# A change to a kernel

A Trainium2 kernel in raw Bass. Each change is traced through the code before it is run; then its result is given, and at the end why.

## The inputs

From the reference program:

~~~python
kernel_name = 'mk_seq_postln_d1_jaxref_r8_7ab0b0'
_drawn_inputs = setup_inputs
def setup_inputs(seed: int=0):
    np.random.seed(seed)
    _w = jnp.asarray
    def _L0_attn_setup():
        import jax, jax.numpy as jnp
        import numpy as np
        import math
        HIDDEN = 128
        HEADS = 16
        HEAD = HIDDEN // HEADS
        B, N = (2, 256)
        NEG_INF = -10000.0
        key = jax.random.key(seed)
        k1, k2, k3, k4, k5 = jax.random.split(key, 5)
        s = 1.0 / math.sqrt(HIDDEN)
        return {'encodings': jax.random.normal(k1, (B, N, HIDDEN), dtype=jnp.float32), 'attn_w': jax.random.uniform(k2, (3 * HIDDEN, HIDDEN), minval=-s, maxval=s, dtype=jnp.float32), 'attn_b': jax.random.uniform(k3, (3 * HIDDEN,), minval=-s, maxval=s, dtype=jnp.float32), 'out_w': jax.random.uniform(k4, (HIDDEN, HIDDEN), minval=-s, maxval=s, dtype=jnp.float32), 'out_b': jax.random.uniform(k5, (HIDDEN,), minval=-s, maxval=s, dtype=jnp.float32)}
    _L0_attn_in = _L0_attn_setup()
    def _L0_ffn_setup():
        import jax, jax.numpy as jnp
        import numpy as np
        INT8_MAX = 127.0
        def _absmax_scale(x, axes):
            amax = jnp.max(jnp.abs(x), axis=axes, keepdims=True)
            return jnp.maximum(amax, 1e-12) / INT8_MAX
        key = jax.random.key(seed)
        k1, k2 = jax.random.split(key)
        lhs = jax.random.normal(k1, (4, 1024, 128), dtype=jnp.float32)
        rhs = jax.random.normal(k2, (128, 128), dtype=jnp.float32)
        return {'lhs': lhs, 'rhs': rhs}
    _L0_ffn_in = _L0_ffn_setup()
    _d = {'L0_attn_encodings': _L0_attn_in['encodings'], 'L0_attn_attn_w': _L0_attn_in['attn_w'], 'L0_attn_attn_b': _L0_attn_in['attn_b'], 'L0_attn_out_w': _L0_attn_in['out_w'], 'L0_attn_out_b': _L0_attn_in['out_b'], 'L0_ffn_rhs': _L0_ffn_in['rhs']}
    _x0 = _d['L0_attn_encodings']
    _d['L0_attn_encodings'] = jax.random.normal(jax.random.fold_in(jax.random.key(seed), 1), (16, 256, 128), dtype=_x0.dtype)
    del _x0
    return _d
def setup_inputs(seed=0):
    import zlib
    import numpy as np
    out = dict(_drawn_inputs(seed))
    spreads = {}
    factors = {}
    for name, (base, spread) in spreads.items():
        noise = np.random.default_rng([zlib.crc32(name.encode()), seed]).standard_normal(out[name].shape)
        drawn = base * np.exp(spread * noise) if base else spread * noise
        out[name] = jnp.asarray(drawn.astype(out[name].dtype))
    for name, factor in factors.items():
        out[name] = (out[name] * factor).astype(out[name].dtype)
    return out
~~~

## The kernel

This version passes the check below. Parts that the changes do not touch are left out, as marked.

~~~python
import concourse.bass as bass
from concourse import mybir
from contextlib import ExitStack
F32 = mybir.dt.float32
BF16 = mybir.dt.bfloat16
ACT = mybir.ActivationFunctionType
ALU = mybir.AluOpType
AX = mybir.AxisListType
NBATCH, TOK, DIM = 16, 256, 128
HEADS, HD = 16, 8
PAIRS = HEADS // 2
TILES = TOK // 128
KB = 64
PARTS = 3
PRODUCTS = ((0, 0), (2, 0), (0, 1), (0, 2), (1, 0), (1, 1))
NPROD, ROWS = len(PRODUCTS), 2 * HD
FIRST_LOADS, READS, WRITES = 3 * NPROD, NPROD, 2 * PARTS
K_PLANE = ROWS * PAIRS * 2 * TOK
LAST_ROW, SHIFT_ROW = NPROD * ROWS, 124
DEPTH = SHIFT_ROW + 4
FIRST_WARM, SECOND_WARM = 4, 8
QK_RING, XT_RING, RING = 4, 4, 3
SCALE = float(HD) ** -0.5
MASKED = -1e30
MAGIC = 12582912.0
INT8_MAX = 127.0
EPS = 1e-5
FULL, ENDS, THIRD = 0, 1, 2
UNITS = [(kind, 4 * g + o) for g in range(2) for kind, o in ((FULL, 0), (FULL, 2), (ENDS, 0), (ENDS, 2), (THIRD, 0))]
NU = len(UNITS)
LEAD = 6
def pieces(u):
    kind, p0 = UNITS[u]
    if kind == FULL:
        return [(p0 + j, 0, TOK * j) for j in range(2)]
    if kind == ENDS:
        return [(p0 + j, blk, TOK * j + at) for j in range(2) for blk, at in ((1, 0), (3, 3 * KB))]
    return [(p0 + j, 2, 2 * KB * j) for j in range(4)]
PV_GROUPS = [(u, u + 1) for u in range(0, NU, 2)]
NPV = len(PV_GROUPS)
PV_OF_UNIT = {u: n for n, us in enumerate(PV_GROUPS) for u in us}
ACT_BANKS, DVE_BANKS = 4, 3
ACT_EXTRAS = {1: [("v", 1), ("zq", -3)], 3: [("q", 4)], 5: [("k", 4)], 7: [("heads", -1)]}
DVE_EXTRAS = {4: [("ffn", -3)], 5: [("pv", -1), ("shift", 1)], 9: [("out", -1)]}
def real(b):
    return 0 <= b < NBATCH
def every_phase():
    return range(-4, NBATCH + 3)
def phases(phase, before={}):
    for b in every_phase():
        if b in before:
            before[b]()
        phase(b)
def max_unit(b, u):
    ahead, unit = divmod(u + LEAD, NU)
    return b + 1 + ahead, unit
def ring_places(unit_of, extras):
    names = []
    for b in every_phase():
        for u in range(NU):
            names.append(unit_of(b, u))
            names += [(what, b + ahead) for what, ahead in extras.get(u, ())]
    return {name: place for place, name in enumerate(n for n in names if real(n[1]))}
ACT_AT = ring_places(lambda b, u: ("exp", b, u), ACT_EXTRAS)
DVE_AT = ring_places(lambda b, u: ("max", *max_unit(b, u)), DVE_EXTRAS)
def build_program(nc, x, xt, wqkv_t, bqkv, wo_t, bo, rhs_t, out):
    ctx = ExitStack()
    with ctx:
        def sb(name, shape, dt=F32):
            return ctx.enter_context(nc.sbuf_tensor(name, shape, dt))
        def ps(name, shape, dt=F32):
            return ctx.enter_context(nc.psum_tensor(name, shape, dt))
        def sem(name):
            return ctx.enter_context(nc.semaphore(name))
# ... lines 75 to 94 left out
        warm = sb("warm", [128, 512], BF16)
        table_taken = sb("table_taken", [128, 1])
        shift_on = sb("shift_on", [128, 2, TOK], BF16)
# ... lines 98 to 100 left out
        qk_rest = sb("qk_rest", [128, 2, TOK])
        qk_parts = [sb(f"qk_parts{i}", [128, PARTS, 2, TOK], BF16) for i in range(2)]
        part = [[qk_parts[i][:, n, :, :] for n in range(PARTS)] for i in range(2)]
        q_move = [sb(f"q_move{i}", [128, PAIRS, TOK], BF16) for i in range(QK_RING)]
        k_stat = [sb(f"k_stat{i}", [128, PAIRS, 2, TOK], BF16) for i in range(QK_RING)]
        v_stat = [sb(f"v_stat{i}", [128, 4, PAIRS, 32]) for i in range(RING)]
        part_max = sb("part_max", [128, 3, PAIRS, 10])
# ... lines 108 to 112 left out
        heads = sb("heads", [128, TILES, DIM])
# ... lines 114 to 123 left out
        stats = [sb(f"stats{n}", [128, TILES, 6]) for n in range(2)]
        moments = [sb(f"moments{n}", [128, TILES, 2]) for n in range(2)]
        rstd = [sb(f"rstd{n}", [128, 3, TILES]) for n in range(2)]
        q_image = [nc.dram_tensor(f"q_image{i}", (PARTS, ROWS, PAIRS * TOK), BF16, kind="Internal").ap()
                   for i in range(QK_RING)]
        k_image = [nc.dram_tensor(f"k_image{i}", (PARTS * K_PLANE + 2 * TOK,), BF16, kind="Internal").ap()
                   for i in range(QK_RING)]
# ... lines 131 to 137 left out
        pool_setup = sem("pool_setup")
        dve_setup = sem("dve_setup")
        pe_setup = sem("pe_setup")
        rows_set = sem("rows_set")
# ... lines 142 to 145 left out
        k0_cast = sem("k0_cast")
        first_loaded = sem("first_loaded")
        warm_zeroed = sem("warm_zeroed")
        warmed = sem("warmed")
        ones_loaded = sem("ones_loaded")
        rows_copied = [sem(f"rows_copied{i}") for i in range(QK_RING)]
        x_loaded = [sem(f"x_loaded{i}") for i in range(RING)]
        xt_loaded = [sem(f"xt_loaded{i}") for i in range(XT_RING)]
        image_written = [sem(f"image_written{i}") for i in range(QK_RING)]
        image_zeroed = [sem(f"image_zeroed{i}") for i in range(QK_RING)]
        qk_loaded = [sem(f"qk_loaded{i}") for i in range(QK_RING)]
# ... lines 157 to 159 left out
        act_emptied = sem("act_emptied")
# ... lines 161 to 163 left out
        def signal(name, n=1):
            s = sem(name)
            per[name] = n
            return name, s
# ... lines 168 to 172 left out
        qk_split = sem("qk_split")
# ... lines 174 to 183 left out
        o_made = signal("o_made", 2)
        def wait(eng, sig, b, n=None):
            if real(b):
                eng.wait_ge(sig[1], per[sig[0]] * b + (per[sig[0]] if n is None else n))
        def wait_ring(eng, sems, b, each, n=1):
            if real(b):
                eng.wait_ge(sems[b % len(sems)], 16 * (each * (b // len(sems)) + n))
        def split_of(b):
            return first_split if b == 0 else qk_split
        def wait_split(eng, b, n):
            if real(b):
                eng.wait_ge(split_of(b), n + 4 * max(b - 1, 0))
        def wait_written(eng, b):
            if real(b) and b > 0:
                eng.wait_ge(image_written[b % QK_RING], 16 * WRITES * (b // QK_RING + (b % QK_RING > 0)))
        def wait_loaded(eng, b):
            if b == 0:
                eng.wait_ge(first_loaded, 16 * FIRST_LOADS)
            elif real(b):
                eng.wait_ge(qk_loaded[b % QK_RING], 16 * READS * (b // QK_RING + (b % QK_RING > 0)))
        def place_first(eng, product, heads):
            q_part, k_part = PRODUCTS[product]
            row = ROWS * product
            if heads is None:
                eng.dma_start(q_move[0][row:row + ROWS, :, :], qk_parts[0][:, q_part, 0, :]).then_inc(first_loaded, 16)
                return
            for s in heads:
                eng.dma_start(k_stat[0][row + HD * s:row + HD * s + HD, :, s, :],
                              qk_parts[0][64 * s:64 * s + 64, k_part, 1, :]).then_inc(first_loaded, 16)
        def wait_place(eng, semaphore, at, name):
            if real(name[1]):
                eng.wait_ge(semaphore, at[name] + 1)
        POOL_FIRST = 13
        DVE_SETUP = 10
        block = ctx.enter_context(nc.Block())
        @block.sync
        def _(sp):
            def zero_image(i):
                whole = k_image[i][0:PARTS * K_PLANE].rearrange("(r a q) -> r a q", r=128, q=512)
                sp.dma_start(whole, warm[:, :].unsqueeze(1).to_broadcast([128, PARTS * K_PLANE // (128 * 512), 512])).then_inc(image_zeroed[i], 16)
            sp.dma_start(xt_in[0][:, :], xt[0]).then_inc(xt_loaded[0], 16)
            sp.dma_start(bias[:, :], bqkv.rearrange("(p x) w -> x p w", p=PAIRS)).then_inc(bias_in, 16)
            sp.dma_start(xt_in[1][:, :], xt[1]).then_inc(xt_loaded[1], 16)
            sp.wait_ge(warm_zeroed, 1)
            zero_image(1)
            sp.dma_start(wo[:, :], wo_t).then_inc(wo_in, 16)
            sp.dma_start(bo_all[:, :], bo.rearrange("(a n) -> a n", a=1).to_broadcast([128, DIM])).then_inc(wo_in, 16)
            sp.dma_start(bias_in_order[:, :], bqkv).then_inc(bias2_in, 16)
            sp.dma_start(rhst[:, :], rhs_t).then_inc(rhs_in, 16)
            for b in range(2, XT_RING):
                sp.dma_start(xt_in[b][:, :], xt[b]).then_inc(xt_loaded[b], 16)
            def load_xt(b):
                if not real(b) or b < XT_RING:
                    return
                wait_place(sp, act_emptied, ACT_AT, ("v", b - XT_RING))
                sp.dma_start(xt_in[b % XT_RING][:, :], xt[b]).then_inc(xt_loaded[b % XT_RING], 16)
            def load_x(b):
                if not real(b):
                    return
                wait(sp, xb_made, b - RING)
                sp.dma_start(x_in[b % RING][:, :, :],
                             x[b].rearrange("(t p) d -> p t d", p=128)).then_inc(x_loaded[b % RING], 16)
            def write_image(b, n):
                if not real(b) or b == 0:
                    return
                if n == 0:
                    wait_split(sp, b, 1)
                    wait_loaded(sp, b - QK_RING)
                    if b <= QK_RING:
                        sp.wait_ge(image_zeroed[b % QK_RING], 16)
                else:
                    wait_split(sp, b, 2 + n)
                k = k_image[b % QK_RING][n * K_PLANE:(n + 1) * K_PLANE + 2 * TOK].rearrange("(s e) -> s e", s=2)
                k = k[:, 0:K_PLANE // 2].rearrange("s (x q) -> s x q", q=2 * TOK)[:, :, 0:TOK]
                sp.dma_start(q_image[b % QK_RING][n].rearrange("x (p q) -> (x p) q", p=PAIRS),
                             qk_parts[b % 2][:, n, 0, :]).then_inc(image_written[b % QK_RING], 16)
                sp.dma_start(k, qk_parts[b % 2][:, n, 1, :]).then_inc(image_written[b % QK_RING], 16)
            def two_of(planes, parts):
                a, b = parts
                if a == b:
                    return planes[a].unsqueeze(0).to_broadcast([2, ROWS, planes.shape[-1]])
                return planes[a:b + 1:b - a]
            def read_image(b):
                if not real(b) or b == 0:
                    return
                wait_written(sp, b)
                wait_place(sp, act_filled, ACT_AT, ("exp", b - QK_RING, NU - 1))
                slot = b % QK_RING
                k = k_image[slot][0:PARTS * K_PLANE].rearrange("(n x q) -> n x q", n=PARTS, x=ROWS)
                for product in range(0, NPROD, 2):
                    rows = slice(ROWS * product, ROWS * (product + 2))
                    q_two, k_two = zip(*PRODUCTS[product:product + 2])
                    sp.dma_start(q_move[slot][rows, :, :], two_of(q_image[slot], q_two)).then_inc(qk_loaded[slot], 16)
                    sp.dma_start(k_stat[slot][rows, :, :, :], two_of(k, k_two)).then_inc(qk_loaded[slot], 16)
            def load_shift(b):
                if not real(b):
                    return
                wait_place(sp, dve_emptied, DVE_AT, ("shift", b))
                wait_place(sp, act_filled, ACT_AT, ("exp", b - QK_RING, NU - 1))
                for part in range(2):
                    row = SHIFT_ROW + 2 * part
                    sp.dma_start(q_move[b % QK_RING][row:row + 2, :, :].rearrange("s p (c q) -> s (p c) q", q=32),
                                 shift[:, part, :]).then_inc(shift_loaded, 16)
            def store(b):
                if not real(b):
                    return
                wait(sp, o_made, b)
                sp.dma_start(out[b].rearrange("(t p) d -> p t d", p=128), o[:, :, :]).then_inc(stored, 16)
            def set_shift_rows():
                sp.wait_ge(pool_setup, POOL_FIRST)
                sp.wait_ge(rows_set, 1)
                sp.dma_start(k_stat[0][SHIFT_ROW:DEPTH, :, :, :],
                             shift_on[SHIFT_ROW:DEPTH, :, :].unsqueeze(1).to_broadcast([4, PAIRS, 2, TOK])).then_inc(ones_loaded, 16)
            def copy_rows(i):
                if i == 1:
                    sp.wait_ge(ones_loaded, 16)
                sp.dma_start(q_move[i][LAST_ROW:SHIFT_ROW, :, :], q_move[0][LAST_ROW:SHIFT_ROW, :, :]).then_inc(rows_copied[i], 16)
                sp.dma_start(k_stat[i][LAST_ROW:DEPTH, :, :, :], k_stat[0][LAST_ROW:DEPTH, :, :, :]).then_inc(rows_copied[i], 16)
            def place_first_queries():
                sp.wait_ge(pool_setup, 1)
                sp.wait_ge(q0_cast, 1)
                for product in (0, 2, 3):
                    place_first(sp, product, None)
                wait_split(sp, 0, 3)
                for product in (4, 5):
                    place_first(sp, product, None)
                wait_split(sp, 0, 4)
                place_first(sp, 1, None)
                sp.wait_ge(rows_set, 1)
                place_first(sp, 3, range(2))
            def phase(b):
                if b == -3:
                    place_first_queries()
                    set_shift_rows()
                    zero_image(2)
                    zero_image(3)
                if b == -1:
                    load_shift(0)
                write_image(b + 3, 2)
                load_xt(b + 5)
                read_image(b + 3)
                if b in (-2, -1, 0):
                    copy_rows(b + 3)
                if b >= 0:
                    load_shift(b + 1)
                load_x(b)
                write_image(b + 4, 0)
                write_image(b + 4, 1)
                if b == -1:
                    zero_image(0)
                store(b - 3)
# ... lines 335 to 337 left out
        def _(pool):
            done = [0]
            def step(ins):
                done[0] += 1
                ins.then_inc(pool_setup, 1)
                pool.wait_ge(pool_setup, done[0])
            step(pool.memset(q_move[0][:, :, :].bitcast(F32), 0.0))
            step(pool.memset(ident[:, :], 0.0))
            step(pool.memset(identb[:, :], 0.0))
            step(pool.memset(causal[:, :], MASKED))
# ... lines 348 to 357 left out
            for row in (SHIFT_ROW, SHIFT_ROW + 2):
                step(pool.affine_select(out=shift_on[:, :, :], in_=shift_on[:, :, :], compare_op=ALU.not_equal, fill=1.0,
                                        base=-row, pattern=[[-1, 2], [0, TOK]], channel_multiplier=1))
            assert done[0] == POOL_FIRST, done[0]
            def split(b, last):
                if not real(b) or b == 0:
                    return
                first, second, third = part[b % 2]
                if not last:
                    wait_place(pool, act_emptied, ACT_AT, ("k", b))
                    wait_written(pool, b - 2)
                    if b == 2:
                        wait_loaded(pool, 0)
                    pool.tensor_copy(first, qk_f[:, :, :]).then_inc(split_of(b), 1)
                    wait_split(pool, b, 1)
                    wait_split(pool, b - 1, 4)
                    pool.tensor_tensor(qk_rest[:, :, :], qk_f[:, :, :], first,
                                       ALU.subtract).then_inc(split_of(b), 1)
                else:
                    wait_split(pool, b, 3)
                    pool.tensor_tensor(third, qk_rest[:, :, :], second,
                                       ALU.subtract).then_inc(split_of(b), 1)
            def add_bias(b):
                if not real(b):
                    return
                wait_ring(pool, x_loaded, b, 1)
                wait_place(pool, dve_emptied, DVE_AT, ("out", b - 1))
                pool.tensor_tensor(xb[:, :, :], x_in[b % RING][:, :, :],
                                   bo_sum[:, :].unsqueeze(1).to_broadcast([128, TILES, DIM]),
                                   ALU.add).then_inc(xb_made[1], 1)
            def norm_factors(b, n, have, made):
                if not real(b):
                    return
                t, m = rstd[n], moments[n]
                wait(pool, have, b)
                pool.tensor_scalar(t[:, 0, :], m[:, :, 1], EPS, 1.0, ALU.add, ALU.mult).then_inc(made[1], 1)
                wait(pool, made, b, 1)
                pool.tensor_tensor(t[:, 0, :], t[:, 0, :], minus_half[:, :], ALU.pow).then_inc(made[1], 1)
                wait(pool, made, b, 2)
                pool.tensor_tensor(t[:, 1, :], m[:, :, 0], t[:, 0, :], ALU.mult).then_inc(made[1], 1)
                wait(pool, made, b, 3)
                pool.tensor_scalar(t[:, 1, :], t[:, 1, :], -1.0, 0.0, ALU.mult, ALU.add).then_inc(made[1], 1)
            def add_residual(b):
                if not real(b):
                    return
                wait_place(pool, dve_emptied, DVE_AT, ("ffn", b))
                wait(pool, o_made, b - 1)
                pool.tensor_tensor(r[:, :, :], ffn[:, :, :], z[b % RING][:, :, :], ALU.add).then_inc(r_made[1], 1)
            def norm2(b):
                if not real(b):
                    return
                wait(pool, rstd2_made, b)
                if real(b - 1):
                    pool.wait_ge(stored, 16 * b)
                for t in range(TILES):
                    pool.tensor_scalar(o[:, t, :], r[:, t, :], rstd[1][:, 0, t:t + 1], rstd[1][:, 1, t:t + 1],
                                       ALU.mult, ALU.add).then_inc(o_made[1], 1)
            def sum_stands():
                pool.wait_ge(dve_setup, DVE_SETUP)
            def phase(b):
                split(b + 3, True)
                norm_factors(b - 2, 0, y_stats, rstd_made)
                add_bias(b - 1)
                add_residual(b - 3)
                split(b + 4, False)
                norm_factors(b - 3, 1, r_stats, rstd2_made)
                norm2(b - 3)
            phases(phase, {1: sum_stands})
        @block.scalar
        def _(act):
            def exponentials(b, u):
                if not real(b):
                    return
                at = ACT_AT["exp", b, u]
                wait(act, pv_done, b - 1, PV_OF_UNIT[u] + 1)
                act.wait_ge(act_filled, at + 1)
                act.activation(probs[u][:, :], act_bank[at % ACT_BANKS][:, :], ACT.Exp,
                               scale=SCALE).then_inc(act_emptied, 1)
            def qk_from_psum(b, w):
# ... lines 437 to 443 left out
                if w == 1:
                    src, dst = src.rearrange("c (b k) -> c b k", b=4), dst.rearrange("c (k b) -> c b k", b=4)
                act.activation(dst, src, ACT.Identity, bias=bias[:, w:w + 1]).then_inc(act_emptied, 1)
            def v_from_psum(b):
                if not real(b):
# ... lines 449 to 457 left out
            def pv_from_psum(b):
                if not real(b):
                    return
                wait(act, pv_done, b)
                wait_place(act, dve_filled, DVE_AT, ("pv", b - 1))
                act.activation(heads_t[:, :, :], pv_bank[:, :, :], ACT.Copy).then_inc(pv_out[1], 1)
            def heads_from_psum(b):
                if not real(b):
                    return
                at = ACT_AT["heads", b]
                wait_place(act, dve_filled, DVE_AT, ("out", b - 1))
                act.wait_ge(act_filled, at + 1)
                act.activation(heads_d[:, :], act_bank[at % ACT_BANKS][:, 0:TOK], ACT.Copy).then_inc(act_emptied, 1)
# ... lines 471 to 478 left out
            def round_z(b):
                if not real(b):
                    return
                wait(act, zscale_made, b)
                wait_place(act, act_filled, ACT_AT, ("zq", b - 1))
                for t in range(TILES):
                    act.activation(zq[:, t, :], z[b % RING][:, t, :], ACT.Copy, bias=MAGIC,
                                   scale=zscale[:, 2, t:t + 1]).then_inc(zq_made[1], 1)
# ... lines 487 to 492 left out
                act.activation(zq_t[:, :], act_bank[at % ACT_BANKS][:, 0:TOK], ACT.Copy,
                               bias=-MAGIC).then_inc(act_emptied, 1)
            def zeros(out, cols):
                src = warm[:, :].bitcast(F32).unsqueeze(1).to_broadcast([128, cols // 256, 256])
                return act.activation(out.rearrange("r (a c) -> r a c", c=256), src, ACT.Copy)
            def first_qk():
                at = ACT_AT["q", 0]
                act.wait_ge(act_filled, at + 1)
                q = act_bank[at % ACT_BANKS][:, 0:TOK]
                act.activation(part[0][0][:, 0, :], q, ACT.Identity, bias=bias[:, 0:1]).then_inc(q0_cast, 1)
                act.activation(qk_f[:, 0, :], q, ACT.Identity, bias=bias[:, 0:1]).then_inc(act_emptied, 1)
                act.wait_ge(rows_set, 1)
                act.wait_ge(k0_cast, 1)
                for product in (0, 1, 4):
                    place_first(act, product, range(2))
                wait_split(act, 0, 3)
                for product in (2, 5):
                    place_first(act, product, range(2))
                wait_split(act, 0, 1)
                zeros(v_stat[0][:, :, :, :].rearrange("r b p i -> r (b p i)"), 1024).then_inc(act_emptied, 1)
            def later_rows():
                for i in range(1, RING):
                    last = zeros(v_stat[i][:, :, :, :].rearrange("r b p i -> r (b p i)"), 1024)
                last.then_inc(act_setup, 1)
                act.wait_ge(act_setup, 1)
                for i in range(RING):
                    for s in range(2):
                        half = slice(64 * s, 64 * s + 64)
                        at = 16 * s + HD
                        act.activation(v_stat[i][half, :, :, at:at + 1],
                                       warm[half, 0:32].rearrange("r (b p i) -> r b p i", b=4, i=1), ACT.Copy, bias=1.0)
            act.dma_start(wqkv[:, :, :], wqkv_t).then_inc(w_in, 16)
            act.wait_ge(warm_zeroed, 1)
            act.activation(table_taken[:, :], warm[:, 0:1], ACT.Exp).then_inc(warmed, 1)
            act.wait_ge(w_in, 16)
            act.activation(wqk[:, 0, :].rearrange("c (x p) -> c x p", p=PAIRS),
                           wqkv[:, 0, :].rearrange("c (p x) -> c x p", p=PAIRS), ACT.Copy).then_inc(wqk_ordered, 1)
            act.wait_ge(bias_in, 16)
            first_qk()
            def phase(b):
                for u in range(NU):
                    exponentials(b, u)
                    if u == 1:
                        pv_from_psum(b - 1)
                        v_from_psum(b + 1)
                        zq_from_psum(b - 3)
                    if u == 3 and b > -4:
                        qk_from_psum(b + 4, 0)
                    if u == 4:
                        norm1(b - 2)
                    if u == 5 and b > -4:
                        qk_from_psum(b + 4, 1)
                    if u == 7:
                        heads_from_psum(b - 1)
                    if u == 8:
                        round_z(b - 2)
            phases(phase, {-1: later_rows})
        @block.vector
        def _(dve):
            def step(ins, n):
                ins.then_inc(dve_setup, 1)
                dve.wait_ge(dve_setup, n)
            dve.memset(warm[:, :].bitcast(F32), 0.0).then_inc(warm_zeroed, 1)
            dve.memset(k_stat[0][:, :, :, :].bitcast(F32), 0.0).then_inc(rows_set, 1)
            dve.memset(part_max[:, :, :, :], MASKED).then_inc(rows_set, 1)
            dve.wait_ge(rows_set, 2)
            dve.wait_ge(w_in, 16)
            dve.tensor_copy(wqk[:, 1, :].rearrange("c (x p) -> c x p", p=PAIRS),
                            wqkv[:, 1, :].rearrange("c (p x) -> c x p", p=PAIRS)).then_inc(wqk_ordered, 1)
            def rhs_scales():
                dve.wait_ge(pool_setup, 10)
                dve.wait_ge(bias2_in, 16)
                step(dve.tensor_scalar(bv_all[:, :], ones[:, :], bias_in_order[:, 2:3], None, ALU.mult), 1)
# ... lines 566 to 569 left out
            def set_up():
                step(dve.tensor_scalar(rhs_int[:, :], rhst[:, :], rcol[:, 2:3], MAGIC, ALU.mult, ALU.add), 5)
                step(dve.tensor_scalar(rhs_tq[:, :], rhs_int[:, :], MAGIC, None, ALU.subtract), 6)
                step(dve.tensor_scalar(rhs_diag[:, :], ident[:, :], rcol[:, 1:2], None, ALU.mult), 7)
            def set_up_sums():
                dve.wait_ge(pe_setup, 2)
                dve.wait_ge(wo_in, 32)
                step(dve.tensor_tensor(bo_sum[:, :], pv_bank[:, 0, 0:DIM], bo_all[:, :], ALU.add), 8)
                step(dve.tensor_copy(rhs_scale[:, :], pv_bank[:, 0, DIM:2 * DIM]), 9)
                dve.wait_ge(pe_setup, 3)
                dve.tensor_copy(rhs_q[:, :], pv_bank[:, 1, 0:64].bitcast(BF16)).then_inc(dve_setup, 1)
# ... lines 581 to 603 left out
            def second_part(b):
                if real(b):
                    wait_split(dve, b, 2)
                    dve.tensor_copy(part[b % 2][1], qk_rest[:, :, :]).then_inc(split_of(b), 1)
# ... lines 608 to 697 left out
            def phase(b):
                if b == -3:
                    second_part(1)
                for u in range(NU):
                    maxima(*max_unit(b, u))
                    if u == 1:
                        first_sum(b - 2, 2)
                    if u == 3:
                        join_maxima(b + 1)
                    if u == 4:
                        scale_ffn(b - 3)
                    if u == 5:
                        normalise(b - 1, 0)
                        make_shift(b + 1, 0)
                        normalise(b - 1, 1)
                        make_shift(b + 1, 1)
                        make_shift(b + 1, 2)
                        if b == -1:
                            rhs_scales()
                            set_up()
                    if u == 6:
                        scales(b - 2, 0)
                        second_stats(b - 3, 0)
                    if u == 7:
                        scales(b - 2, 1)
                        second_stats(b - 3, 1)
                        scales(b - 2, 2)
                    if u == 8 and b > -3:
                        second_part(b + 4)
                    if u == 9:
                        first_sum(b - 1, 0)
                        first_sum(b - 1, 1)
                        if b == -1:
                            set_up_sums()
            def split_first():
                at = ACT_AT["k", 0]
                dve.wait_ge(bias_in, 16)
                dve.wait_ge(act_filled, at + 1)
                k = act_bank[at % ACT_BANKS][:, 0:TOK].rearrange("c (b k) -> c b k", b=4)
                k_first = part[0][0][:, 1, :].rearrange("c (k b) -> c b k", b=4)
                k_rest = qk_rest[:, 1, :].rearrange("c (k b) -> c b k", b=4)
                dve.tensor_scalar(k_first, k, bias[:, 1:2], None, ALU.add).then_inc(k0_cast, 1)
                dve.wait_ge(k0_cast, 1)
                dve.scalar_tensor_tensor(out=k_rest, in0=k, scalar=bias[:, 1:2], in1=k_first, op0=ALU.add,
                                         op1=ALU.subtract).then_inc(first_split, 1)
                wait_place(dve, act_emptied, ACT_AT, ("q", 0))
                dve.tensor_tensor(qk_rest[:, 0, :], qk_f[:, 0, :], part[0][0][:, 0, :],
                                  ALU.subtract).then_inc(first_split, 1)
                second_part(0)
                wait_split(dve, 0, 3)
                dve.tensor_tensor(part[0][2], qk_rest[:, :, :], part[0][1],
                                  ALU.subtract).then_inc(first_split, 1)
            split_first()
            phases(phase)
        @block.tensor
        def _(pe):
            def act_ring(name):
                at = ACT_AT[name]
                if at >= ACT_BANKS:
                    pe.wait_ge(act_emptied, at + 1 - ACT_BANKS)
                return act_bank[at % ACT_BANKS]
            def dve_ring(name):
                at = DVE_AT[name]
                if at >= DVE_BANKS:
                    pe.wait_ge(dve_emptied, at + 1 - DVE_BANKS)
                return dve_bank[at % DVE_BANKS]
            def scores(b, u, bank, rows):
                kind, p0 = UNITS[u]
                for p, blk, at in pieces(u):
                    keys = k_stat[b % QK_RING][0:rows, p, :, :].rearrange("r s (k b) -> r (s k) b", b=4)[:, :, blk]
                    pe.matmul(bank[:, at:at + TOK - blk * KB], keys, q_move[b % QK_RING][0:rows, p, blk * KB:TOK],
                              start=(at == 0), stop=False, skip_group_check=True)
                columns = bank[:, :].rearrange("k (p n q) -> k p n q", p=2, q=KB)[:, :, 0:(1, 4, 4)[kind]:(1, 3, 2)[kind], :]
                return pe.matmul(columns, identb[:, :],
                                 causal[:, :].unsqueeze(1).unsqueeze(1).to_broadcast([128, 2, 1 if kind == FULL else 2, KB]),
                                 start=False, stop=True, skip_group_check=True)
            def scores_for_max(b, u):
                if not real(b):
                    return
                if u == 0:
                    if b == 0:
                        pe.wait_ge(pool_setup, 10)
                    wait_loaded(pe, b)
                    if 0 < b < QK_RING:
                        pe.wait_ge(rows_copied[b], 32)
                scores(b, u, dve_ring(("max", b, u)), SHIFT_ROW).then_inc(dve_filled, 1)
            def scores_for_exp(b, u):
                if not real(b):
                    return
                if u == 0:
                    if b == 0:
                        warm_up(SECOND_WARM)
                        pe.wait_ge(ones_loaded, 16)
                    pe.wait_ge(shift_loaded, 32 * (b + 1))
                scores(b, u, act_ring(("exp", b, u)), DEPTH).then_inc(act_filled, 1)
            def pv(b, n):
                if not real(b):
                    return
                us = PV_GROUPS[n]
                if n == 0:
                    wait(pe, pv_out, b - 1)
                    wait_place(pe, act_emptied, ACT_AT, ("v", b))
                wait_place(pe, act_emptied, ACT_AT, ("exp", b, us[-1]))
                for u in us:
                    for p, blk, at in pieces(u):
                        col = 32 * (p % 4)
                        last = pe.matmul(pv_bank[col:col + 32, p // 4, blk * KB:TOK], v_stat[b % RING][:, blk, p, :],
                                         probs[u][:, at:at + TOK - blk * KB], start=(n == 0), stop=(blk == 2),
                                         skip_group_check=True)
                last.then_inc(pv_done[1], 1)
            def turn_maxima(b):
                if not real(b):
# ... lines 810 to 887 left out
            def warm_up(n):
                pe.wait_ge(warm_zeroed, 1)
                for _ in range(n):
                    last = pe.matmul(pv_bank[:, :, :], warm[:, 0:128], warm[:, :], start=True, stop=True)
                last.then_inc(warmed, 1)
            def phase(b):
                if b < -1:
                    project_qk(b + 4, 0)
                    project_qk(b + 4, 1)
                for u in range(NU):
                    scores_for_max(*max_unit(b, u))
                    scores_for_exp(b, u)
                    if u == 1:
                        pv(b - 1, 4)
                        project_v(b + 1)
                        turn_zq(b - 3)
                    if u == 3:
                        if b >= -1:
                            project_qk(b + 4, 0)
                        pv(b, 0)
                    if u == 4:
                        feed_forward(b - 3)
                    if u == 5:
                        turn_pv(b - 1)
                        turn_maxima(b + 1)
                        if b >= -1:
                            project_qk(b + 4, 1)
                        pv(b, 1)
                        if b == NBATCH:
                            warm_up(4)
                    if u == 7:
                        turn_heads(b - 1)
                        pv(b, 2)
                        if b == NBATCH:
                            warm_up(2)
                    if u == 9:
                        if b == -1:
                            setup()
                        project_out(b - 1)
                        pv(b, 3)
# ... lines 928 to 931 left out
def kernel(L0_attn_encodings, L0_attn_attn_w, L0_attn_attn_b, L0_attn_out_w, L0_attn_out_b, L0_ffn_rhs):
# ... lines 933 to 948 left out
    args = [nc.dram_tensor(n, a.shape, mybir.dt.from_np(a.dtype), kind="ExternalInput").ap() for n, a in arrays.items()]
    out = nc.dram_tensor("out_dram", (NBATCH, TOK, DIM), F32, kind="ExternalOutput").ap()
# ... lines 951 to 954 left out
~~~

## The check

Each version is built for the chip and then run in the instruction-level simulator with its race detector on. The run must end, and the outputs must be finite and agree with the reference within bounds. A version can fail by a data race, a semaphore race, a deadlock, NaN or inf, wrong values, a read of memory that it has not written, or a refusal by the build. The simulator fills memory that was never written with NaN and refuses most reads of bytes that still belong to an earlier tile.

## Change 1, to the kernel above

~~~diff
--- before.py
+++ after.py
@@ -14,11 +14,13 @@
 PARTS = 3
 PRODUCTS = ((0, 0), (2, 0), (0, 1), (0, 2), (1, 0), (1, 1))
 NPROD, ROWS = len(PRODUCTS), 2 * HD
-FIRST_LOADS, READS, WRITES = 3 * NPROD, NPROD, 2 * PARTS
-K_PLANE = ROWS * PAIRS * 2 * TOK
+FIRST_LOADS, READS, WRITES = 2 * NPROD, NPROD, 2 * PARTS
+PAD = 32
+Q_PAIR, K_PAIR = TOK + PAD, 2 * TOK + PAD
+K_PLANE = ROWS * PAIRS * K_PAIR
 LAST_ROW, SHIFT_ROW = NPROD * ROWS, 124
 DEPTH = SHIFT_ROW + 4
-FIRST_WARM, SECOND_WARM = 4, 8
+FIRST_WARM = 4
 QK_RING, XT_RING, RING = 4, 4, 3
 SCALE = float(HD) ** -0.5
 MASKED = -1e30
@@ -101,6 +103,7 @@
         qk_rest = sb("qk_rest", [128, 2, TOK])
         qk_parts = [sb(f"qk_parts{i}", [128, PARTS, 2, TOK], BF16) for i in range(2)]
         part = [[qk_parts[i][:, n, :, :] for n in range(PARTS)] for i in range(2)]
+        k_apart = sb("k_apart", [128, PARTS, 2, TOK], BF16)
         q_move = [sb(f"q_move{i}", [128, PAIRS, TOK], BF16) for i in range(QK_RING)]
         k_stat = [sb(f"k_stat{i}", [128, PAIRS, 2, TOK], BF16) for i in range(QK_RING)]
         v_stat = [sb(f"v_stat{i}", [128, 4, PAIRS, 32]) for i in range(RING)]
@@ -124,7 +127,7 @@
         stats = [sb(f"stats{n}", [128, TILES, 6]) for n in range(2)]
         moments = [sb(f"moments{n}", [128, TILES, 2]) for n in range(2)]
         rstd = [sb(f"rstd{n}", [128, 3, TILES]) for n in range(2)]
-        q_image = [nc.dram_tensor(f"q_image{i}", (PARTS, ROWS, PAIRS * TOK), BF16, kind="Internal").ap()
+        q_image = [nc.dram_tensor(f"q_image{i}", (PARTS, ROWS * PAIRS, Q_PAIR), BF16, kind="Internal").ap()
                    for i in range(QK_RING)]
         k_image = [nc.dram_tensor(f"k_image{i}", (PARTS * K_PLANE + 2 * TOK,), BF16, kind="Internal").ap()
                    for i in range(QK_RING)]
@@ -147,8 +150,8 @@
         first_loaded = sem("first_loaded")
         warm_zeroed = sem("warm_zeroed")
         warmed = sem("warmed")
-        ones_loaded = sem("ones_loaded")
-        rows_copied = [sem(f"rows_copied{i}") for i in range(QK_RING)]
+        k_apart_made = sem("k_apart_made")
+        rows_stand = [sem(f"rows_stand{i}") for i in range(QK_RING)]
         x_loaded = [sem(f"x_loaded{i}") for i in range(RING)]
         xt_loaded = [sem(f"xt_loaded{i}") for i in range(XT_RING)]
         image_written = [sem(f"image_written{i}") for i in range(QK_RING)]
@@ -201,31 +204,27 @@
                 eng.wait_ge(first_loaded, 16 * FIRST_LOADS)
             elif real(b):
                 eng.wait_ge(qk_loaded[b % QK_RING], 16 * READS * (b // QK_RING + (b % QK_RING > 0)))
-        def place_first(eng, product, heads):
+        def shift_rows(i):
+            out = k_stat[i][LAST_ROW:128, :, :, :].bitcast(F32)
+            return out, shift_on[LAST_ROW:128, :, :].bitcast(F32).unsqueeze(1).to_broadcast([128 - LAST_ROW, PAIRS, 2, TOK // 2])
+        def place_first(eng, product, w):
             q_part, k_part = PRODUCTS[product]
             row = ROWS * product
-            if heads is None:
+            if w == 0:
                 eng.dma_start(q_move[0][row:row + ROWS, :, :], qk_parts[0][:, q_part, 0, :]).then_inc(first_loaded, 16)
-                return
-            for s in heads:
-                eng.dma_start(k_stat[0][row + HD * s:row + HD * s + HD, :, s, :],
-                              qk_parts[0][64 * s:64 * s + 64, k_part, 1, :]).then_inc(first_loaded, 16)
+            else:
+                eng.dma_start(k_stat[0][row:row + ROWS, :, :, :], k_apart[:, k_part, :, :]).then_inc(first_loaded, 16)
         def wait_place(eng, semaphore, at, name):
             if real(name[1]):
                 eng.wait_ge(semaphore, at[name] + 1)
-        POOL_FIRST = 13
+        POOL_FIRST = 14
         DVE_SETUP = 10
         block = ctx.enter_context(nc.Block())
         @block.sync
         def _(sp):
-            def zero_image(i):
-                whole = k_image[i][0:PARTS * K_PLANE].rearrange("(r a q) -> r a q", r=128, q=512)
-                sp.dma_start(whole, warm[:, :].unsqueeze(1).to_broadcast([128, PARTS * K_PLANE // (128 * 512), 512])).then_inc(image_zeroed[i], 16)
             sp.dma_start(xt_in[0][:, :], xt[0]).then_inc(xt_loaded[0], 16)
             sp.dma_start(bias[:, :], bqkv.rearrange("(p x) w -> x p w", p=PAIRS)).then_inc(bias_in, 16)
             sp.dma_start(xt_in[1][:, :], xt[1]).then_inc(xt_loaded[1], 16)
-            sp.wait_ge(warm_zeroed, 1)
-            zero_image(1)
             sp.dma_start(wo[:, :], wo_t).then_inc(wo_in, 16)
             sp.dma_start(bo_all[:, :], bo.rearrange("(a n) -> a n", a=1).to_broadcast([128, DIM])).then_inc(wo_in, 16)
             sp.dma_start(bias_in_order[:, :], bqkv).then_inc(bias2_in, 16)
@@ -243,6 +242,9 @@
                 wait(sp, xb_made, b - RING)
                 sp.dma_start(x_in[b % RING][:, :, :],
                              x[b].rearrange("(t p) d -> p t d", p=128)).then_inc(x_loaded[b % RING], 16)
+            def zero_image(i):
+                blocks = k_image[i][0:PARTS * K_PLANE].rearrange("(r a q) -> r a q", r=128, q=K_PAIR)[:, :, 0:2 * TOK]
+                sp.dma_start(blocks, warm[:, :].unsqueeze(1).to_broadcast([128, PARTS, 2 * TOK])).then_inc(image_zeroed[i], 16)
             def write_image(b, n):
                 if not real(b) or b == 0:
                     return
@@ -253,28 +255,29 @@
                         sp.wait_ge(image_zeroed[b % QK_RING], 16)
                 else:
                     wait_split(sp, b, 2 + n)
-                k = k_image[b % QK_RING][n * K_PLANE:(n + 1) * K_PLANE + 2 * TOK].rearrange("(s e) -> s e", s=2)
-                k = k[:, 0:K_PLANE // 2].rearrange("s (x q) -> s x q", q=2 * TOK)[:, :, 0:TOK]
-                sp.dma_start(q_image[b % QK_RING][n].rearrange("x (p q) -> (x p) q", p=PAIRS),
+                half = K_PLANE // 2
+                k = k_image[b % QK_RING][n * K_PLANE:n * K_PLANE + 2 * (half + TOK)].rearrange("(s e) -> s e", s=2)
+                k = k[:, 0:half].rearrange("s (x q) -> s x q", q=K_PAIR)[:, :, 0:TOK]
+                sp.dma_start(q_image[b % QK_RING][n, :, 0:TOK],
                              qk_parts[b % 2][:, n, 0, :]).then_inc(image_written[b % QK_RING], 16)
                 sp.dma_start(k, qk_parts[b % 2][:, n, 1, :]).then_inc(image_written[b % QK_RING], 16)
-            def two_of(planes, parts):
+            def two_of(planes, parts, size):
                 a, b = parts
                 if a == b:
-                    return planes[a].unsqueeze(0).to_broadcast([2, ROWS, planes.shape[-1]])
-                return planes[a:b + 1:b - a]
+                    return planes[a, :, 0:size].unsqueeze(0).to_broadcast([2, ROWS * PAIRS, size])
+                return planes[a:b + 1:b - a, :, 0:size]
             def read_image(b):
                 if not real(b) or b == 0:
                     return
                 wait_written(sp, b)
                 wait_place(sp, act_filled, ACT_AT, ("exp", b - QK_RING, NU - 1))
                 slot = b % QK_RING
-                k = k_image[slot][0:PARTS * K_PLANE].rearrange("(n x q) -> n x q", n=PARTS, x=ROWS)
+                k = k_image[slot][0:PARTS * K_PLANE].rearrange("(n x q) -> n x q", n=PARTS, q=K_PAIR)
                 for product in range(0, NPROD, 2):
                     rows = slice(ROWS * product, ROWS * (product + 2))
                     q_two, k_two = zip(*PRODUCTS[product:product + 2])
-                    sp.dma_start(q_move[slot][rows, :, :], two_of(q_image[slot], q_two)).then_inc(qk_loaded[slot], 16)
-                    sp.dma_start(k_stat[slot][rows, :, :, :], two_of(k, k_two)).then_inc(qk_loaded[slot], 16)
+                    sp.dma_start(q_move[slot][rows, :, :], two_of(q_image[slot], q_two, TOK)).then_inc(qk_loaded[slot], 16)
+                    sp.dma_start(k_stat[slot][rows, :, :, :], two_of(k, k_two, 2 * TOK)).then_inc(qk_loaded[slot], 16)
             def load_shift(b):
                 if not real(b):
                     return
@@ -289,44 +292,31 @@
                     return
                 wait(sp, o_made, b)
                 sp.dma_start(out[b].rearrange("(t p) d -> p t d", p=128), o[:, :, :]).then_inc(stored, 16)
-            def set_shift_rows():
-                sp.wait_ge(pool_setup, POOL_FIRST)
-                sp.wait_ge(rows_set, 1)
-                sp.dma_start(k_stat[0][SHIFT_ROW:DEPTH, :, :, :],
-                             shift_on[SHIFT_ROW:DEPTH, :, :].unsqueeze(1).to_broadcast([4, PAIRS, 2, TOK])).then_inc(ones_loaded, 16)
-            def copy_rows(i):
-                if i == 1:
-                    sp.wait_ge(ones_loaded, 16)
-                sp.dma_start(q_move[i][LAST_ROW:SHIFT_ROW, :, :], q_move[0][LAST_ROW:SHIFT_ROW, :, :]).then_inc(rows_copied[i], 16)
-                sp.dma_start(k_stat[i][LAST_ROW:DEPTH, :, :, :], k_stat[0][LAST_ROW:DEPTH, :, :, :]).then_inc(rows_copied[i], 16)
-            def place_first_queries():
-                sp.wait_ge(pool_setup, 1)
+            def place_first_batch():
                 sp.wait_ge(q0_cast, 1)
                 for product in (0, 2, 3):
-                    place_first(sp, product, None)
+                    place_first(sp, product, 0)
                 wait_split(sp, 0, 3)
                 for product in (4, 5):
-                    place_first(sp, product, None)
+                    place_first(sp, product, 0)
                 wait_split(sp, 0, 4)
-                place_first(sp, 1, None)
-                sp.wait_ge(rows_set, 1)
-                place_first(sp, 3, range(2))
+                place_first(sp, 1, 0)
+                sp.wait_ge(k_apart_made, 6)
+                place_first(sp, 3, 1)
             def phase(b):
                 if b == -3:
-                    place_first_queries()
-                    set_shift_rows()
-                    zero_image(2)
-                    zero_image(3)
-                if b == -1:
-                    load_shift(0)
+                    place_first_batch()
+                    zero_image(1)
                 write_image(b + 3, 2)
+                if b < 0:
+                    load_shift(b + 1)
+                read_image(b + 3)
                 load_xt(b + 5)
-                read_image(b + 3)
-                if b in (-2, -1, 0):
-                    copy_rows(b + 3)
                 if b >= 0:
                     load_shift(b + 1)
                 load_x(b)
+                if b in (-2, -1):
+                    zero_image(b + 4)
                 write_image(b + 4, 0)
                 write_image(b + 4, 1)
                 if b == -1:
@@ -341,7 +331,7 @@
                 done[0] += 1
                 ins.then_inc(pool_setup, 1)
                 pool.wait_ge(pool_setup, done[0])
-            step(pool.memset(q_move[0][:, :, :].bitcast(F32), 0.0))
+            step(pool.memset(q_move[0][LAST_ROW:128, :, :].bitcast(F32), 0.0))
             step(pool.memset(ident[:, :], 0.0))
             step(pool.memset(identb[:, :], 0.0))
             step(pool.memset(causal[:, :], MASKED))
@@ -358,7 +348,17 @@
             for row in (SHIFT_ROW, SHIFT_ROW + 2):
                 step(pool.affine_select(out=shift_on[:, :, :], in_=shift_on[:, :, :], compare_op=ALU.not_equal, fill=1.0,
                                         base=-row, pattern=[[-1, 2], [0, TOK]], channel_multiplier=1))
+            step(pool.memset(k_apart[:, :, :, :].bitcast(F32), 0.0))
             assert done[0] == POOL_FIRST, done[0]
+            def set_k_apart():
+                for n in range(PARTS):
+                    if n == 0:
+                        pool.wait_ge(k0_cast, 1)
+                    else:
+                        wait_split(pool, 0, 2 + n)
+                    for s in range(2):
+                        half = slice(64 * s, 64 * s + 64)
+                        pool.tensor_copy(k_apart[half, n, s, :], part[0][n][half, 1, :]).then_inc(k_apart_made, 1)
             def split(b, last):
                 if not real(b) or b == 0:
                     return
@@ -422,6 +422,7 @@
                 split(b + 4, False)
                 norm_factors(b - 3, 1, r_stats, rstd2_made)
                 norm2(b - 3)
+            set_k_apart()
             phases(phase, {1: sum_stands})
         @block.scalar
         def _(act):
@@ -493,7 +494,8 @@
                 act.activation(zq_t[:, :], act_bank[at % ACT_BANKS][:, 0:TOK], ACT.Copy,
                                bias=-MAGIC).then_inc(act_emptied, 1)
             def zeros(out, cols):
-                src = warm[:, :].bitcast(F32).unsqueeze(1).to_broadcast([128, cols // 256, 256])
+                rows = out.shape[0]
+                src = warm[128 - rows:128, :].bitcast(F32).unsqueeze(1).to_broadcast([rows, cols // 256, 256])
                 return act.activation(out.rearrange("r (a c) -> r a c", c=256), src, ACT.Copy)
             def first_qk():
                 at = ACT_AT["q", 0]
@@ -501,16 +503,21 @@
                 q = act_bank[at % ACT_BANKS][:, 0:TOK]
                 act.activation(part[0][0][:, 0, :], q, ACT.Identity, bias=bias[:, 0:1]).then_inc(q0_cast, 1)
                 act.activation(qk_f[:, 0, :], q, ACT.Identity, bias=bias[:, 0:1]).then_inc(act_emptied, 1)
-                act.wait_ge(rows_set, 1)
-                act.wait_ge(k0_cast, 1)
+                act.wait_ge(k_apart_made, 2)
                 for product in (0, 1, 4):
-                    place_first(act, product, range(2))
-                wait_split(act, 0, 3)
+                    place_first(act, product, 1)
+                act.wait_ge(k_apart_made, 4)
                 for product in (2, 5):
-                    place_first(act, product, range(2))
+                    place_first(act, product, 1)
                 wait_split(act, 0, 1)
                 zeros(v_stat[0][:, :, :, :].rearrange("r b p i -> r (b p i)"), 1024).then_inc(act_emptied, 1)
+            def clear_queries(i):
+                last = zeros(q_move[i][LAST_ROW:128, :, :].rearrange("r p q -> r (p q)").bitcast(F32), 1024)
+                last.then_inc(rows_stand[i], 1)
             def later_rows():
+                for i in (2, 3):
+                    clear_queries(i)
+                    act.activation(*shift_rows(i), ACT.Copy).then_inc(rows_stand[i], 1)
                 for i in range(1, RING):
                     last = zeros(v_stat[i][:, :, :, :].rearrange("r b p i -> r (b p i)"), 1024)
                 last.then_inc(act_setup, 1)
@@ -546,16 +553,14 @@
                         heads_from_psum(b - 1)
                     if u == 8:
                         round_z(b - 2)
-            phases(phase, {-1: later_rows})
+            phases(phase, {-2: lambda: clear_queries(1), -1: later_rows})
         @block.vector
         def _(dve):
             def step(ins, n):
                 ins.then_inc(dve_setup, 1)
                 dve.wait_ge(dve_setup, n)
             dve.memset(warm[:, :].bitcast(F32), 0.0).then_inc(warm_zeroed, 1)
-            dve.memset(k_stat[0][:, :, :, :].bitcast(F32), 0.0).then_inc(rows_set, 1)
-            dve.memset(part_max[:, :, :, :], MASKED).then_inc(rows_set, 1)
-            dve.wait_ge(rows_set, 2)
+            dve.memset(part_max[:, :, :, :], MASKED)
             dve.wait_ge(w_in, 16)
             dve.tensor_copy(wqk[:, 1, :].rearrange("c (x p) -> c x p", p=PAIRS),
                             wqkv[:, 1, :].rearrange("c (p x) -> c x p", p=PAIRS)).then_inc(wqk_ordered, 1)
@@ -747,6 +752,9 @@
                 wait_split(dve, 0, 3)
                 dve.tensor_tensor(part[0][2], qk_rest[:, :, :], part[0][1],
                                   ALU.subtract).then_inc(first_split, 1)
+                dve.wait_ge(pool_setup, POOL_FIRST - 1)
+                for i in range(2):
+                    dve.tensor_copy(*shift_rows(i)).then_inc(rows_stand[i], 1)
             split_first()
             phases(phase)
         @block.tensor
@@ -778,16 +786,13 @@
                     if b == 0:
                         pe.wait_ge(pool_setup, 10)
                     wait_loaded(pe, b)
-                    if 0 < b < QK_RING:
-                        pe.wait_ge(rows_copied[b], 32)
+                    if b < QK_RING:
+                        pe.wait_ge(rows_stand[b], 1 if b == 0 else 2)
                 scores(b, u, dve_ring(("max", b, u)), SHIFT_ROW).then_inc(dve_filled, 1)
             def scores_for_exp(b, u):
                 if not real(b):
                     return
                 if u == 0:
-                    if b == 0:
-                        warm_up(SECOND_WARM)
-                        pe.wait_ge(ones_loaded, 16)
                     pe.wait_ge(shift_loaded, 32 * (b + 1))
                 scores(b, u, act_ring(("exp", b, u)), DEPTH).then_inc(act_filled, 1)
             def pv(b, n):
~~~

### Trace

**Step 1. The hunks, in order.**
- Constants: `FIRST_LOADS` 18→12; `K_PAIR`=544, `Q_PAIR`=288, `K_PLANE`=16·8·544=69632; `SECOND_WARM` gone.
- New SBUF `k_apart` [128,3,2,256] bf16; `q_image` becomes (3,128,288).
- Semaphores `ones_loaded`, `rows_copied` replaced by `k_apart_made`, `rows_stand[i]`.
- `shift_rows(i)`: `k_stat[i]` rows 96..127 from `shift_on`; `place_first` loads keys from `k_apart`; `POOL_FIRST`=14.
- SP preamble loses `sp.wait_ge(warm_zeroed, 1)` and `zero_image(1)`.
- `zero_image`, `write_image`, `two_of`, `read_image` use the padded pitch.
- `set_shift_rows`, `copy_rows` removed; SP phase reordered.
- Pool: memset of `q_move[0]` rows 96..127 only; memset of `k_apart`; `set_k_apart`.
- ACT: `zeros` takes a row count; `first_qk` waits on `k_apart_made`; `clear_queries`; `later_rows` writes slots 2, 3.
- DVE: memset of `k_stat[0]` gone; memset of `part_max` loses `rows_set` increment and wait; `shift_rows(0..1)` copies added.
- PE: waits on `rows_stand`; second warm-up and `ones_loaded` wait gone.

**Step 2. Counts.** SP issues query loads for products 0,2,3,4,5,1 and key load 3: 7. ACT issues key loads 0,1,4,2,5: 5. Total 12 = `2 * NPROD`. `k_apart_made` reaches 2, 4, 6 after parts 0, 1, 2. Products 0,1,4 have `k_part` 0 (wait 2), products 2,5 have 1 (wait 4), product 3 has 2 (wait 6). `rows_stand[0]` gets one DVE increment (wait 1); `[1]` one DVE and one ACT (wait 2); `[2]`, `[3]` two ACT each (wait 2). Every wait equals its full count.

**Step 3. Image addressing.** `k_image` holds 3·69632+512 = 209408 elements. For n=2, `write_image` slices to 139264+2·(34816+256) = 209408, exactly the end. With s=1 starting at half+256 and 64 rows of pitch 544, partition 64+x lands in row 64+x, columns 256..511; partition x in columns 0..255. `zero_image` covers 384 rows of 544, columns 0..511, from `warm` (512 wide). `read_image` reads columns 0..511 of 128 rows per plane; the pad columns are never read. `k_apart[half, n, s, :]` builds the same split for batch 0 over a zeroed tile. The element counts match: 128·512 against 16·8·2·256.

**Step 4. Is `warm` zero before `zero_image(1)`?** SP has passed `q0_cast`≥1, incremented by ACT after `act.wait_ge(warm_zeroed, 1)`. That chain closes it. `write_image(1, 0)` follows in phase -3 with `image_zeroed[1]`≥16; slots 2, 3, 0 are zeroed in phases -2, -1, -1, ahead of `write_image` for b=2, 3, 4 (phases -2, -1, 0).

**Step 5. `k_apart` and `qk_parts[0]`.** The memset is a `step`, so Pool waits for it. Part 0 waits `k0_cast`; parts 1, 2 wait `first_split`≥3, 4. The overwrite by `split(2)` waits `wait_loaded(pool, 0)`, whose key loads followed `k_apart_made`. Starts 0 and 64 in SBUF are legal for Pool.

**Step 6. Rows 96..127.** Memset of `q_move[0]` is `pool_setup` 1; PE waits 10. `shift_on` is complete at step 13; DVE waits `POOL_FIRST - 1` = 13. ACT's read of `shift_on` in `later_rows` follows `k_apart_made`, which Pool raises after step 14. `clear_queries(1)` writes rows 124..127 of `q_move[1]`, also written by `load_shift(1)`: that DMA waits `dve_emptied` at ("shift", 1), which follows the max scores of batch 1, which PE issued after `rows_stand[1]`≥2. `scores_for_exp(0)` reads `k_stat[0]` rows to 127 after PE's earlier wait on `rows_stand[0]`. These accesses are ordered by those waits.

**Step 7. Deadlock from the new order?** PE needs `rows_stand[1]` at max(1,0), phase -1, u=4; ACT clears slot 1 before phase -2, after ("q",1), ("k",1) only. `later_rows` runs before ACT's phase -1, after ("k",2), whose `qk_f` waits are in left-out lines of `qk_from_psum`. In SP's phase -1, `load_shift(0)` now comes after `write_image(2, 2)`, which needs `split(2, True)` on Pool. That needs `second_part(2)` at DVE phase -2, u=8, after maxima(0,0..4), which need batch 0's loads. Pool's `split(2, False)` needs `wait_written(0)` (no wait) and `wait_loaded(0)`. ("shift", 0) comes at DVE phase -1, u=5, after maxima(1,0) and (1,1), which need `read_image(1)`, issued in SP phase -2. No cycle appears in these lines.

**Step 8. Who orders the memset of `part_max`?** Before: `dve.memset(part_max...).then_inc(rows_set, 1)` then `dve.wait_ge(rows_set, 2)`. After: `dve.memset(part_max[:, :, :, :], MASKED)` with no increment and no wait. The passing code paid for a completion wait on this fill, and the fill of `MASKED` exists so that columns the maxima never write hold -1e30 when they are read. The memset now signals no semaphore, so no other engine can wait on it by name. What follows on DVE: the `tensor_copy` into `wqk[:, 1, :]` increments `wqk_ordered`, which DVE's printed lines never wait on. Then `split_first` has `tensor_scalar(k_first...).then_inc(k0_cast, 1)` and `dve.wait_ge(k0_cast, 1)`, a same-engine wait on a later instruction; `wait_split(dve, 0, 3)` is another. Does completion of a later DVE instruction imply completion of the memset? The Trainium skill, "PSUM — Partial Sum Buffer", states that the VectorE queue is strict FIFO. The Trainium skill, "VectorE: DVE Perf Modes", warns that a same-engine read-after-write between consecutive ops is stale without a semaphore, and states that one intervening DVE op removes it. Here at least five DVE instructions and two waits on their completions stand between the memset and the first `maxima(0, 0)` at phase -2, u=4. The accesses in `maxima` and `join_maxima` are left out. On the printed lines `dve.wait_ge(k0_cast, 1)` closes the gap.

**Step 9. Removed `warm_up(SECOND_WARM)`.** It wrote `pv_bank` and incremented `warmed`. No printed line waits on `warmed`; waits in left-out lines are not judged. `pv(0,0)` uses `start=(n == 0)` and does not depend on that warm-up for group 0. Groups 0, 1 write pairs 0..3 and `ENDS` blocks; group 2 opens pairs 4, 5 at `p // 4` = 1 with `start=False`. `pv_bank` took a [128, 512] fp32 matmul, so it is one bank; group 0's starts for pairs 0..3 clear the bits of all four quadrants, so column half 1 is overwritten. The first warm-up and `setup` had already written the bank.

**Step 10. Operand legality.** The ACT and DVE copies start at partition 96, 32 partitions, one SBUF input each, fp32 views of bf16 pairs. ACT Copy of the pattern 0x3F803F80 is a normal fp32 value and zeros stay zeros. `zeros` reads `warm[96:128]`, the same quadrant as its output. `k_apart` adds 3072 bytes per partition; the total cannot be formed.

**Step 11. Weighing.** Counts, addresses and cross-engine orders close. The riskiest new access is the unsignalled memset of `part_max`, closed by `dve.wait_ge(k0_cast, 1)` on the FIFO queue; a data race there is the possible fault. Next is ACT's `sheet` of slot 2, 3 rows in `later_rows`, correctly `shift_rows(2..3)`, closed by `rows_stand[b]`≥2. The forecast is a pass.

Verdict before the run: it passes the check (chance of passing: 62 in 100).

### Result

The version failed with a data race.

~~~text
RaceCondition: Serialization hazard (Pool instruction with Q7 core 0 reading SBUF partitions 64-79 then Pool instruction with Q7 core 4 reading SBUF partitions 64-79): the earlier instruction is Pool instruction #25 and engine Pool is only synchronized with Pool instructions through #23 when the current instruction issues; two Q7 cores both reading, or both writing, the same 16 SBUF partitions at the same time can corrupt data and hang the Pool engine (seen on trn2 hardware). Make the Pool engine wait for the earlier instruction's completion before it issues the current one.
Earlier instruction:
I-536 :  PL TensorCopy out=[dt.bfloat16@k_apart_set+99584:[[1536, 64], [1, 256]]] in=[dt.bfloat16@qk_parts0_set+99584:[[1536, 64], [1, 256]]]  update:S[k_apart_made]++1
Current instruction:
I-538 :  PL TensorCopy wait:S[act_emptied]>=4 out=[dt.bfloat16@qk_parts1_set:[[1536, 128], [1, 512]]] in=[dt.float32@qk_f_set:[[512, 128], [1, 512]]]  update:S[qk_split]++1
~~~

## Why change 1 failed

Another version passed the same check. Against the failing version:

~~~diff
--- before.py
+++ after.py
@@ -359,6 +359,7 @@
                     for s in range(2):
                         half = slice(64 * s, 64 * s + 64)
                         pool.tensor_copy(k_apart[half, n, s, :], part[0][n][half, 1, :]).then_inc(k_apart_made, 1)
+                        pool.wait_ge(k_apart_made, 2 * n + s + 1)
             def split(b, last):
                 if not real(b) or b == 0:
                     return
~~~

I-536 is the last copy of `set_k_apart`. Its offset 99584 = 64·1536 + 2·512 + 256 gives partition 64, n=2, s=1. I-538 is Pool's next compute, `pool.tensor_copy(first, qk_f[:, :, :])` in `split(1, False)`, over 128 partitions.

Its only wait is `act_emptied`≥4. ACT raises that after `act.wait_ge(k_apart_made, 4)`, so it covers parts 0 and 1, likely the message's #23. Nothing makes Pool wait for 6.

The rule comes from the message. In the copy that starts at partition 64, core 0 reads partitions 64-79. In the full copy, core 4 reads them. Two cores must not both read, or both write, the same 16 partitions at once, even of different tensors.

The Trainium skill, "GPSIMD Engine Reference", says that consecutive Pool instructions are no barrier between cores.

In the passing kernel, this copy followed `step`, which waits on each instruction that it is given. The repair, `pool.wait_ge(k_apart_made, 2 * n + s + 1)`, reaches 6 after I-536. That is a real completion wait and cures the fault; the last wait alone was not run. The message reports corruption and hangs seen on trn2.

The trace in hindsight. Step 5 closed `set_k_apart` with "Starts 0 and 64 in SBUF are legal for Pool." It checked the waits before each copy and the later overwrite by `split(2)`, but never asked what Pool issues next. It assumed that Pool instructions on different tensors need no order.

The printed code gave the cue. Every printed Pool setup instruction goes through `step`, while the six new copies only increment `k_apart_made` and Pool never waits on it. Running `phase` by hand shows that phase -4 emits nothing and that phase -3 emits the 128-partition copy of `split(1, False)`. That copy waits only on `act_emptied`≥4, which covers four of the six increments.

Step 11 ranked the `part_max` memset of step 8 as the main risk. The passing version keeps that memset unsignalled, which settles nothing about the chip. Step 11 also names `sheet`, which is not in the printed code. The counts in steps 2 to 4 hold on recount.

To carry over. When a change adds a Pool instruction that starts at partition 64, find the next Pool instruction that covers those partitions from a different start. Check that a wait (directly or through another engine, as `act_emptied`≥4 did for parts 0 and 1) or an explicit drain on Pool covers the first one's completion, even when the two touch different tensors.
